# A change to a kernel

A Trainium2 kernel in Tile for eight cores. Each change is traced through the code before it is run; then its result is given, and at the end why.

## The inputs

From the reference program:

~~~python
kernel_name = 'mk_flamingo_gated_d1_seqx_r4_6d0349'
~~~

The reference program's inputs, by name, type and shape, before any split over the cores:

~~~text
x: bfloat16 [4, 512, 256]
ctx_1024: bfloat16 [4, 1024, 256]
g_xattn: bfloat16 [1]
g_ffn: bfloat16 [1]
L0_xattn_Wq: bfloat16 [256, 256]
L0_xattn_bq: bfloat16 [256]
L0_xattn_Wk: bfloat16 [256, 256]
L0_xattn_bk: bfloat16 [256]
L0_xattn_Wv: bfloat16 [256, 256]
L0_xattn_bv: bfloat16 [256]
L0_xattn_Wo: bfloat16 [256, 256]
L0_xattn_bo: bfloat16 [256]
L0_ffn_gate_w: bfloat16 [256, 8]
L0_ffn_gate_b: bfloat16 [8]
L0_ffn_sw1: bfloat16 [1, 256, 512]
L0_ffn_sb1: bfloat16 [1, 512]
L0_ffn_sw2: bfloat16 [1, 256, 256]
L0_ffn_sb2: bfloat16 [1, 256]
L0_ffn_rw1: bfloat16 [8, 256, 512]
L0_ffn_rb1: bfloat16 [8, 512]
L0_ffn_rw2: bfloat16 [8, 256, 256]
L0_ffn_rb2: bfloat16 [8, 256]
~~~

## The kernel

This version passes the check below.

~~~python
import numpy as np
import concourse.bass as bass
from concourse import mybir
from concourse.libnrt import (
    PhysicalAddress,
    get_dma_mask_from_physical,
    logical_to_physical_core_id,
)
BF = mybir.dt.bfloat16
FP = mybir.dt.float32
FR = mybir.dt.float32r
HF = mybir.dt.float16
AF = mybir.ActivationFunctionType
ALU = mybir.AluOpType
P = 128
NE = 9
def input_shard_spec():
    return {
        "x": (("core_a", "core_b"), "hbm", None),
        "ctx_1024": (("core_a", "core_b"), None, None),
    }
def kernel(tc, ins, outs):
    nc = tc.nc
    out = outs[0].rearrange("b s d -> (b s) d")
    with (
        tc.tile_pool(name="const", bufs=1) as cp,
        tc.tile_pool(name="work", bufs=2) as wp,
        tc.tile_pool(name="ptp", bufs=4) as ptp,
        tc.tile_pool(name="ps_o", bufs=1, space=bass.MemoryType.PSUM) as ps_o,
        tc.tile_pool(name="ps_w", bufs=3, space=bass.MemoryType.PSUM) as ps_w,
        tc.manual_schedule(),
    ):
        body(tc, nc, ins, out, cp, wp, ptp, ps_o, ps_w)
def body(tc, nc, ins, out, cp, wp, ptp, ps_o, ps_w):
    ps_s = None
    def bank(shape, dt=FP):
        return ps_w.tile(shape, dt, tag="w", name="w")
    def const(shape, dt, name):
        return cp.tile(shape, dt, name=name)
    row = lambda n: ins[n].rearrange("(a b) -> a b", a=1)
    half = lambda n: ins[n].rearrange("(c p) d -> p c d", p=P)
    x_sb = const([P, 2, 256], BF, "x_sb")
    ctx = const([P, 8, 256], BF, "ctx")
    wn = {n: const([P, 2, 256], BF, "wn_" + n) for n in ("Wk", "Wq", "Wv", "Wo")}
    xs = ins["x"][0].rearrange("(h p) d -> p h d", p=P)
    cs = ins["ctx_1024"][0].rearrange("(k p) d -> p k d", p=P)
    nc.sync.dma_start(out=x_sb[:, 0, :], in_=xs[:, 0, :])
    nc.scalar.dma_start(out=wn["Wk"][:], in_=half("L0_xattn_Wk"))
    nc.sync.dma_start(out=ctx[:, 0:2, :], in_=cs[:, 0:2, :])
    nc.scalar.dma_start(out=wn["Wq"][:], in_=half("L0_xattn_Wq"))
    nc.sync.dma_start(out=ctx[:, 2:4, :], in_=cs[:, 2:4, :])
    nc.sync.dma_start(out=ctx[:, 4:8, :], in_=cs[:, 4:8, :])
    nc.sync.dma_start(out=wn["Wv"][:], in_=half("L0_xattn_Wv"))
    nc.sync.dma_start(out=x_sb[:, 1, :], in_=xs[:, 1, :])
    nc.sync.dma_start(out=wn["Wo"][:], in_=half("L0_xattn_Wo"))
    nc.scalar.preload_act_table(AF.Exp)
    ident32 = const([P, P], FP, "ident32")
    ident = const([P, P], BF, "ident")
    identh = const([P, P], HF, "identh")
    hm8 = const([P, 8], FP, "hm8")
    hm = const([P, 4], FP, "hm")
    nc.gpsimd.memset(ident32[:], 1.0)
    nc.gpsimd.affine_select(out=ident32[:], in_=ident32[:], compare_op=ALU.is_equal, fill=0.0, base=0, pattern=[[-1, P]], channel_multiplier=1)
    idle = const([P, 512], BF, "idle")
    nc.vector.memset(idle[:], 0.0)
    brow = const([P, 3, 256], BF, "brow")
    nc.vector.memset(brow[:], 0.0)
    nc.gpsimd.dma_start(out=brow[0:1, 0, :], in_=row("L0_xattn_bq"))
    nc.gpsimd.dma_start(out=brow[0:1, 1, :], in_=row("L0_xattn_bv"))
    nc.gpsimd.memset(hm8[:], 1.0)
    nc.gpsimd.affine_select(out=hm8[:], in_=hm8[:], compare_op=ALU.is_ge, fill=0.0, base=0, pattern=[[-16, 8]], channel_multiplier=1)
    nc.gpsimd.affine_select(out=hm8[:], in_=hm8[:], compare_op=ALU.is_ge, fill=0.0, base=15, pattern=[[16, 8]], channel_multiplier=-1)
    nc.gpsimd.tensor_tensor(hm[:], hm8[:, 0:4], hm8[:, 4:8], op=ALU.add)
    mhalf = const([P, 1], FP, "mhalf")
    nc.vector.memset(mhalf[:], -0.5)
    ebase = const([P, 8], FP, "ebase")
    nc.vector.memset(ebase[:], float(np.e))
    nc.vector.tensor_copy(ident[:], ident32[:])
    nc.vector.tensor_copy(identh[:], ident32[:])
    V = const([P, 8, 16, 17], BF, "V")
    nc.vector.memset(V[:, :, :, 16:17], 1.0)
    b1_pad = const([P, 512], BF, "b1_pad")
    b2_pad = const([P, 256], BF, "b2_pad")
    nc.vector.memset(b1_pad[:], 0.0)
    nc.vector.memset(b2_pad[:], 0.0)
    one0 = lambda n: ident[:, 0:1].to_broadcast([P, n])
    gts = const([P, 2], BF, "gts")
    gateb = const([P, 8], BF, "gateb")
    gatew = const([P, 2, 8], BF, "gatew")
    w1 = const([P, 2, NE, 512], BF, "w1")
    w2 = const([P, 2, NE, 256], BF, "w2")
    nc.sync.dma_start(out=brow[0:1, 2, :], in_=row("L0_xattn_bo"))
    nc.sync.dma_start(out=gts[:, 0:1], in_=row("g_xattn").to_broadcast([P, 1]))
    nc.sync.dma_start(out=gts[:, 1:2], in_=row("g_ffn").to_broadcast([P, 1]))
    nc.sync.dma_start(out=gateb[:], in_=row("L0_ffn_gate_b").to_broadcast([P, 8]))
    nc.sync.dma_start(out=gatew[:], in_=ins["L0_ffn_gate_w"].rearrange("(c p) e -> p c e", p=P))
    nc.sync.dma_start(out=b1_pad[0:8, :], in_=ins["L0_ffn_rb1"][:, :])
    nc.sync.dma_start(out=b1_pad[8:9, :], in_=ins["L0_ffn_sb1"][:, :])
    nc.sync.dma_start(out=b2_pad[0:8, :], in_=ins["L0_ffn_rb2"][:, :])
    nc.sync.dma_start(out=b2_pad[8:9, :], in_=ins["L0_ffn_sb2"][:, :])
    for c in range(2):
        nc.sync.dma_start(out=w1[:, c, 8, :], in_=ins["L0_ffn_sw1"][0][c * P:(c + 1) * P, :])
    for c in range(2):
        nc.sync.dma_start(out=w1[:, c, 0:8, :], in_=ins["L0_ffn_rw1"][:, c * P:(c + 1) * P, :].rearrange("e p f -> p e f"))
    for c in range(2):
        nc.sync.dma_start(out=w2[:, c, 8, :], in_=ins["L0_ffn_sw2"][0][c * P:(c + 1) * P, :])
        nc.sync.dma_start(out=w2[:, c, 0:8, :], in_=ins["L0_ffn_rw2"][:, c * P:(c + 1) * P, :].rearrange("e p f -> p e f"))
    def norm_a(src):
        st = wp.tile([P, 6], FP, tag="st", name="st")
        mv = wp.tile([P, 2], FP, tag="mv", name="mv")
        ve = wp.tile([P, 1], FP, tag="ve", name="ve")
        rs = wp.tile([P, 1], FP, tag="rs", name="rs")
        nc.vector.bn_stats(st[:], src)
        nc.vector.bn_aggr(mv[:], st[:])
        nc.vector.tensor_scalar(ve[:], mv[:, 1:2], 1e-5, None, op0=ALU.add)
        nc.gpsimd.tensor_tensor(rs[:], ve[:], mhalf[:], op=ALU.pow)
        return mv, rs
    def norm_b(src, dst, mr):
        nc.vector.tensor_scalar(dst, src, mr[0][:, 0:1], mr[1][:], op0=ALU.subtract, op1=ALU.mult)
    wT = {n: const([P, 2, 256], BF, "wT_" + n) for n in ("Wk", "Wq", "Wv")}
    woR = const([P, 2, 256], FR, "woR")
    ctxT = const([P, 2, 1024], BF, "ctxT")
    KT = const([P, 2, 1024], BF, "KT")
    QX = const([P, 2, 2, 4, P], BF, "QX")
    xn = const([P, 2, 256], HF, "xn")
    xnT = const([P, 2, 2, P], HF, "xnT")
    def t_weight(n, copy, pt=None):
        pt = bank([P, 2, 256], BF) if pt is None else pt
        for o in range(2):
            for c in range(2):
                nc.tensor.transpose(pt[:, c, o * P:(o + 1) * P], wn[n][:, o, c * P:(c + 1) * P], ident[:])
        copy(wT[n][:] if n in wT else woR[:], pt[:])
    def t_ctx(k0, k1, copy, pt=None):
        n = (k1 - k0) * P
        pt = bank([P, 2, n], BF) if pt is None else pt
        for c in range(2):
            for k in range(k0, k1):
                nc.tensor.transpose(pt[:, c, (k - k0) * P:(k - k0 + 1) * P], ctx[:, k, c * P:(c + 1) * P], ident[:])
        copy(ctxT[:, :, k0 * P:k1 * P], pt[:])
    Nx = {}
    def t_x(h):
        Nx[h] = norm_a(x_sb[:, h, :])
    def t_x1(h):
        norm_b(x_sb[:, h, :], xn[:, h, :], Nx[h])
    def t_x2(h):
        pt = bank([P, 2, P], HF)
        for c in range(2):
            nc.tensor.transpose(pt[:, c, :], xn[:, h, c * P:(c + 1) * P], identh[:])
        nc.vector.tensor_copy(xnT[:, h, :, :], pt[:])
    def proj_k(m, k0, k1, copy):
        n = (k1 - k0) * P
        pk = bank([P, n])
        for c in range(2):
            nc.tensor.matmul(pk[:], lhsT=wT["Wk"][:, c, m * P:(m + 1) * P], rhs=ctxT[:, c, k0 * P:k1 * P], start=c == 0, stop=c == 1)
        copy(KT[:, m, k0 * P:k1 * P], pk[:])
    Qp = {}
    def proj_q(m, hv, key=0):
        pq = Qp[m, hv, key] = bank([P, P])
        nc.tensor.matmul(pq[:], lhsT=brow[:, 0, m * P:(m + 1) * P], rhs=one0(P), start=True, stop=False)
        for c in range(2):
            nc.tensor.matmul(pq[:], lhsT=wT["Wq"][:, c, m * P:(m + 1) * P], rhs=xnT[:, hv, c, :], start=False, stop=c == 1)
    def expand_q(m, hv, hs, key=0, act=False):
        for h in hs:
            if act:
                nc.scalar.activation(QX[:, m, hv, h, :], Qp[m, hv, key][:], AF.Copy, scale=hm[:, h:h + 1])
            else:
                nc.vector.tensor_scalar(QX[:, m, hv, h, :], Qp[m, hv, key][:], hm[:, h:h + 1], None, op0=ALU.mult)
    def proj_v(k2, copy):
        pv = bank([P, 2, 256])
        for i in range(2):
            kt = 2 * k2 + i
            for c in range(2):
                nc.tensor.matmul(pv[:, i, :], lhsT=ctxT[:, c, kt * P:(kt + 1) * P], rhs=wT["Wv"][:, c, :], start=c == 0, stop=c == 1)
        copy(
            V[:, 2 * k2:2 * k2 + 2, :, 0:16].rearrange("p a h d -> p (a h) d"),
            pv[:].rearrange("p a (h d) -> p (a h) d", d=16))
    def order(g):
        hv, r = divmod(g, 16)
        pair, r = divmod(r, 4)
        m, i = divmod(r, 2)
        return hv, m, 2 * pair + i
    Sb, Pb, Ob = {}, {}, {}
    def score(g):
        hv, m, kt = order(g)
        S = Sb[g] = ps_s.tile([P, 2, 4, P], FP, tag="S", name="S")
        for i in range(2):
            r = slice(64 * i, 64 * i + 64)
            nc.tensor.matmul(S[:, i, :, :], lhsT=KT[r, m, kt * P:(kt + 1) * P], rhs=QX[r, m, hv, :, :], start=True, stop=True, tile_position=(64 * i, 0))
    def expo(g):
        Pb[g] = ptp.tile([P, 8, P], BF, tag="pt", name="pt")
        nc.scalar.activation(Pb[g][:], Sb.pop(g)[:].rearrange("p a b q -> p (a b) q"), AF.Exp, scale=0.25)
    def pv(g):
        hv, m, kt = order(g)
        if g % 16 == 0:
            Ob[hv] = ps_o.tile([P, 16, 17], FP, tag="O", name="O")
        O, pt = Ob[hv], Pb.pop(g)
        for h in range(8):
            head = m * 8 + h
            nc.tensor.matmul(O[:, head, :], lhsT=pt[:, h, :], rhs=V[:, kt, head, :], start=g % 16 == 0 and h == 0, stop=kt == 7, skip_group_check=True)
    tg = const([P, 2], FP, "tg")
    D = [dict() for _ in range(2)]
    dv_copy = nc.vector.tensor_copy
    ac_copy = nc.scalar.copy
    b1c = const([P, 4, NE], FP, "b1c")
    hb1 = const([P, 2, NE], FP, "hb1")
    bvB = const([P, 2, P], FR, "bvB")
    def bias_cols():
        pb = bank([P, 4, NE])
        for f in range(4):
            nc.tensor.matmul(pb[:, f, :], lhsT=b1_pad[:, f * P:(f + 1) * P], rhs=ident[:, 0:NE], start=True, stop=True)
        nc.vector.tensor_copy(b1c[:], pb[:])
        nc.vector.tensor_scalar(hb1[:], pb[:, 0:2, :], 0.5, None, op0=ALU.mult)
        pv_ = bank([P, 2, P])
        for c in range(2):
            nc.tensor.matmul(pv_[:, c, :], lhsT=brow[:, 1, c * P:(c + 1) * P], rhs=one0(P), start=True, stop=True)
        nc.vector.tensor_copy(bvB[:], pv_[:])
    def out_a(hv):
        O = Ob[hv]
        rc = wp.tile([P, 16], FP, tag="rc", name="rc")
        nc.vector.reciprocal(rc[:], O[:, :, 16])
        at = D[hv]["at"] = wp.tile([P, 16, 16], FP, tag="at", name="at")
        nc.vector.tensor_tensor(at[:], O[:, :, 0:16], rc[:].unsqueeze(2).to_broadcast([P, 16, 16]), op=ALU.mult)
    def out_b(hv):
        pa = bank([P, 2, P])
        for c in range(2):
            nc.tensor.transpose(pa[:, c, :], D[hv]["at"][:, 8 * c:8 * c + 8, :].rearrange("p h d -> p (h d)"), ident32[:])
        aT = D[hv]["aT"] = wp.tile([P, 2, P], FR, tag="aT", name="aT")
        dv_copy(aT[:], pa[:])
    def out_c0(hv):
        po = D[hv]["po"] = bank([P, 256])
        nc.tensor.matmul(po[:], lhsT=one0(P), rhs=brow[:, 2, :], start=True, stop=False)
        for c in range(2):
            nc.tensor.matmul(po[:], lhsT=bvB[:, c, :], rhs=woR[:, c, :], start=False, stop=False)
    def out_c(hv):
        po = D[hv]["po"]
        for c in range(2):
            nc.tensor.matmul(po[:], lhsT=D[hv]["aT"][:, c, :], rhs=woR[:, c, :], start=False, stop=c == 1)
        x1 = D[hv]["x1"] = wp.tile([P, 256], FP, tag="x1", name="x1")
        nc.vector.scalar_tensor_tensor(x1[:], po[:], tg[:, 0:1], x_sb[:, hv, :], op0=ALU.mult, op1=ALU.add)
        D[hv]["mr"] = norm_a(x1[:])
    def out_c2(hv):
        xn2 = D[hv]["xn2"] = wp.tile([P, 256], HF, tag="xn2", name="xn2")
        norm_b(D[hv]["x1"][:], xn2[:], D[hv]["mr"])
    def out_d(hv):
        px = bank([P, 2, P], HF)
        for c in range(2):
            nc.tensor.transpose(px[:, c, :], D[hv]["xn2"][:, c * P:(c + 1) * P], identh[:])
        xT = D[hv]["xT"] = wp.tile([P, 2, P], HF, tag="xT", name="xT")
        dv_copy(xT[:], px[:])
    def gate_a(hv):
        xT = D[hv]["xT"]
        pg = bank([P, 8])
        for c in range(2):
            nc.tensor.matmul(pg[:], lhsT=xT[:, c, :], rhs=gatew[:, c, :], start=c == 0, stop=c == 1)
        lg = wp.tile([P, 8], FP, tag="lg", name="lg")
        nc.vector.tensor_tensor(lg[:], pg[:], gateb[:], op=ALU.add)
        m8 = wp.tile([P, 8], FP, tag="m8", name="m8")
        nc.vector.max(m8[:], lg[:])
        ld = wp.tile([P, 8], FP, tag="ld", name="ld")
        nc.vector.tensor_scalar(ld[:], lg[:], m8[:, 0:1], None, op0=ALU.subtract)
        ex = wp.tile([P, 8], FP, tag="ex", name="ex")
        nc.gpsimd.tensor_tensor(ex[:], ebase[:], ld[:], op=ALU.pow)
        mk = wp.tile([P, 8], FP, tag="mk", name="mk")
        nc.vector.tensor_scalar(mk[:], lg[:], m8[:, 1:2], None, op0=ALU.is_ge)
        D[hv].update(ex=ex, mk=mk)
    def gate_b(hv):
        ex, mk = D[hv]["ex"], D[hv]["mk"]
        sm = wp.tile([P, 1], FP, tag="sm", name="sm")
        nc.vector.tensor_reduce(sm[:], ex[:], axis=mybir.AxisListType.X, op=ALU.add)
        rm = wp.tile([P, 1], FP, tag="rm", name="rm")
        nc.vector.reciprocal(rm[:], sm[:])
        cw = cws[hv]
        nc.vector.scalar_tensor_tensor(cw[:, 0:8], ex[:], rm[:], mk[:], op0=ALU.mult, op1=ALU.mult)
    def gate_c(hv):
        cw = cws[hv]
        cwB = D[hv]["cwB"] = wp.tile([P, 8, P], BF, tag="cwB", name="cwB")
        for q in range(2):
            pb = bank([P, 4, P])
            for e in range(4):
                nc.tensor.matmul(pb[:, e, :], lhsT=cw[:, 4 * q + e:4 * q + e + 1].to_broadcast([P, P]), rhs=ident[:], start=True, stop=True)
            (ac_copy if hv else dv_copy)(cwB[:, 4 * q:4 * q + 4, :], pb[:])
        pw = bank([NE, P], BF)
        nc.tensor.transpose(pw[:], cw[:], ident[:])
        nc.vector.tensor_copy(cwT[hv][0:NE, :], pw[:])
    cws = [const([P, NE], BF, "cw%d" % i) for i in range(2)]
    cwT = [const([P, P], BF, "cwT%d" % i) for i in range(2)]
    H = [const([P, NE, 2, P], BF, "H%d" % i) for i in range(2)]
    yo = [const([P, 256], BF, "yo%d" % i) for i in range(2)]
    AB = {}
    def up(e, hv, ab=None):
        ab = AB[e, hv] = bank([P, 4, P]) if ab is None else ab
        for f in range(4):
            for c in range(2):
                nc.tensor.matmul(ab[:, f, :], lhsT=w1[:, c, e, f * P:(f + 1) * P], rhs=D[hv]["xT"][:, c, :], start=c == 0, stop=c == 1)
    def act(e, hv):
        act_1(e, hv)
        act_2(e, hv)
    def act_1(e, hv):
        ab = AB[e, hv]
        sg = wp.tile([P, 2, P], BF, tag="sg", name="sg")
        th = wp.tile([P, 2, P], BF, tag="th", name="th")
        for f in range(2):
            nc.scalar.activation(th[:, f, :], ab[:, f, :], AF.Tanh, bias=hb1[:, f, e:e + 1], scale=0.5)
        nc.gpsimd.tensor_scalar(sg[:], th[:], 0.5, 0.5, op0=ALU.mult, op1=ALU.add)
        if e < 8:
            cb = D[hv]["cwB"][:, e:e + 1, :].to_broadcast([P, 2, P])
            nc.vector.tensor_tensor(sg[:], sg[:], cb, op=ALU.mult)
        ss = D[hv]["ss", e] = wp.tile([P, 2, P], BF, tag="ss", name="ss")
        for f in range(2):
            nc.vector.scalar_tensor_tensor(ss[:, f, :], ab[:, f, :], b1c[:, f, e:e + 1], sg[:, f, :], op0=ALU.add, op1=ALU.mult)
    def act_2(e, hv):
        ab, ss = AB.pop((e, hv)), D[hv]["ss", e]
        for f in range(2):
            nc.vector.scalar_tensor_tensor(H[hv][:, e, f, :], ab[:, 2 + f, :], b1c[:, 2 + f, e:e + 1], ss[:, f, :], op0=ALU.add, op1=ALU.mult)
    def act_s(e, hv):
        ab = AB[e, hv]
        sg = D[hv]["sg", e] = wp.tile([P, 2, P], BF, tag="sgs", name="sg", bufs=4)
        for f in range(2):
            nc.scalar.activation(sg[:, f, :], ab[:, f, :], AF.Silu, bias=b1c[:, f, e:e + 1])
    def act_h(e, hv):
        ab, sg = AB.pop((e, hv)), D[hv]["sg", e]
        for f in range(2):
            nc.vector.scalar_tensor_tensor(H[hv][:, e, f, :], ab[:, 2 + f, :], b1c[:, 2 + f, e:e + 1], sg[:, f, :], op0=ALU.add, op1=ALU.mult)
    def act_w(e, hv, eng=None):
        cb = D[hv]["cwB"][:, e:e + 1, :].to_broadcast([P, 2, P])
        (eng or nc.vector).tensor_tensor(H[hv][:, e], H[hv][:, e], cb, op=ALU.mult)
    def down(hv, es, last=False):
        y = D[hv]["y"]
        for e in es:
            for f in range(2):
                nc.tensor.matmul(y[:], lhsT=H[hv][:, e, f, :], rhs=w2[:, f, e, :], start=False, stop=last and e == es[-1] and f == 1)
    def down_start(hv):
        y = D[hv]["y"] = ps_o.tile([P, 256], FP, tag="O", name="y") if hv == 0 else bank([P, 256])
        nc.tensor.matmul(y[:], lhsT=cwT[hv][:], rhs=b2_pad[:], start=True, stop=False)
    def finish(hv):
        nc.vector.scalar_tensor_tensor(yo[hv][:], D[hv]["y"][:], tg[:, 1:2], D[hv]["x1"][:], op0=ALU.mult, op1=ALU.add)
    ps_cm = tc.tile_pool(name="ps_s", bufs=2, space=bass.MemoryType.PSUM)
    ps_s = ps_cm.__enter__()
    junk = ps_o.tile([P, 512], FP, tag="O", name="junk")
    for _ in range(5):
        nc.tensor.matmul(junk[:], lhsT=idle[:, 0:P], rhs=idle[:], start=True, stop=True)
    pa = ps_s.tile([P, 2, 2, 512], BF, tag="S", name="pa")
    pb = ps_s.tile([P, 2, 2, 512], BF, tag="S", name="pb")
    sub = lambda t, i: t[:, i].rearrange("p a n -> p (a n)")[:, 0:512].rearrange("p (c n) -> p c n", c=2)
    t_x(0)
    t_weight("Wk", ac_copy, sub(pa, 0))
    t_x1(0)
    t_ctx(0, 2, dv_copy, sub(pb, 0))
    t_weight("Wq", ac_copy)
    t_x2(0)
    proj_k(0, 0, 2, ac_copy)
    proj_q(0, 0)
    proj_q(0, 0, 1)
    expand_q(0, 0, (0, 1))
    expand_q(0, 0, (2, 3), key=1, act=True)
    score(0)
    score(1)
    proj_q(1, 0)
    proj_k(1, 0, 2, dv_copy)
    expand_q(1, 0, range(4))
    t_weight("Wv", dv_copy)
    t_ctx(2, 4, dv_copy)
    recv = const([P, 2, 8, 256], BF, "recv")
    nc.gpsimd.memset(recv[:], 0.0)
    for hv in range(2):
        nc.gpsimd.memset(cwT[hv][:], 0.0)
        nc.gpsimd.memset(cws[hv][:, 8:9], 1.0)
    fill = {g: [] for g in range(33)}
    add = lambda g, f, *a, **k: fill[g].append(lambda: f(*a, **k))
    add(0, proj_v, 0, dv_copy)
    add(0, proj_k, 0, 2, 4, dv_copy)
    add(1, proj_k, 1, 2, 4, dv_copy)
    add(2, t_ctx, 4, 6, dv_copy)
    add(2, proj_v, 1, dv_copy)
    add(3, proj_k, 0, 4, 6, dv_copy)
    add(4, proj_k, 1, 4, 6, dv_copy)
    add(5, t_ctx, 6, 8, dv_copy)
    add(6, proj_v, 2, dv_copy)
    add(7, proj_k, 0, 6, 8, dv_copy)
    add(8, proj_k, 1, 6, 8, dv_copy)
    add(9, proj_v, 3, dv_copy)
    add(3, t_x, 1)
    add(5, t_x1, 1)
    add(6, t_x2, 1)
    add(9, proj_q, 0, 1)
    add(9, expand_q, 0, 1, range(4))
    add(11, proj_q, 1, 1)
    add(11, expand_q, 1, 1, range(4))
    add(12, lambda: nc.scalar.activation(tg[:], gts[:], AF.Tanh))
    add(12, t_weight, "Wo", dv_copy)
    add(14, bias_cols)
    add(16, out_a, 0)
    add(17, out_b, 0)
    add(16, out_c0, 0)
    add(18, out_c, 0)
    add(20, out_c2, 0)
    add(21, out_d, 0)
    add(22, gate_a, 0)
    add(24, gate_b, 0)
    add(25, gate_c, 0)
    for g, e in ((22, 8), (24, 0), (26, 1), (27, 2), (29, 3), (30, 4)):
        add(g, up, e, 0)
        add(g + (3 if e == 0 else 2), act_1, e, 0)
        if e != 4:
            add(g + (3 if e == 0 else 2), act_2, e, 0)
    for g in range(32):
        expo(g)
        if g + 2 < 32:
            score(g + 2)
        if g:
            pv(g - 1)
        for f in fill[g]:
            f()
    pv(31)
    out_c0(1)
    out_a(1)
    ps_cm.__exit__(None, None, None)
    with tc.tile_pool(name="ps_t", bufs=4, space=bass.MemoryType.PSUM, reuse_waits="tile") as ps_t:
        def up_w(e, hv):
            ab = AB[e, hv] = ps_t.tile([P, 4, P], FP, tag="t", name="t")
            up(e, hv, ab)
        up_w(5, 0)
        for f in fill[32]:
            f()
        nc.scalar.preload_act_table(AF.Silu)
        act_s(5, 0)
        out_b(1)
        act_2(4, 0)
        up_w(6, 0)
        act_s(6, 0)
        out_c(1)
        act_h(5, 0)
        up_w(7, 0)
        act_s(7, 0)
        out_c2(1)
        act_w(5, 0, nc.gpsimd)
        act_h(6, 0)
        down_start(0)
        down(0, [8, 0, 1, 2, 3])
        out_d(1)
        gate_a(1)
        act_w(6, 0, nc.gpsimd)
        act_h(7, 0)
        act_w(7, 0, nc.gpsimd)
        for e in (8, 0, 1):
            up_w(e, 1)
            act_s(e, 1)
            act_h(e, 1)
        gate_b(1)
        up_w(2, 1)
        act_s(2, 1)
        act_h(2, 1)
        up(3, 1)
        gate_c(1)
        act_s(3, 1)
        act_h(3, 1)
        down(0, [4, 5, 6, 7], True)
        act_w(0, 1)
        act_w(1, 1, nc.gpsimd)
        up_w(4, 1)
        act_s(4, 1)
        act_h(4, 1)
        act_w(2, 1)
        act_w(3, 1, nc.gpsimd)
        up_w(5, 1)
        act_s(5, 1)
        act_h(5, 1)
        act_w(4, 1, nc.gpsimd)
        finish(0)
        down_start(1)
        down(1, [8, 0])
        up_w(6, 1)
        act_s(6, 1)
        act_h(6, 1)
        act_w(5, 1)
        up_w(7, 1)
        act_s(7, 1)
        act_w(6, 1)
        act_h(7, 1)
        act_w(7, 1)
        down(1, [1, 2, 3, 4, 5, 6, 7], True)
        finish(1)
    groups = [list(range(8))]
    with tc.collective(replica_groups=groups, shared_outs=[recv[:]], sems=2) as cc:
        for arm in tc.SwitchCoreId([mybir.EngineType.Pool]):
            rank = arm.logical % 8
            base = arm.logical - rank
            root = logical_to_physical_core_id(base, arm.node_id_4)
            pa = PhysicalAddress.from_phys(root, node_id=arm.node_id_4)
            if not rank:
                cc.wait_entry_barrier(synchronizes=[recv[:]])
            for hv in range(2):
                if rank:
                    cc.remote_dma(
                        recv[:, hv, rank, :], yo[hv][:],
                        remote_sem=cc.sems[hv], pid=pa.pnc, routing_id=pa.rid,
                        dma_engine_mask=get_dma_mask_from_physical(int(arm) % 128, root))
                else:
                    total = sum(
                        bin(get_dma_mask_from_physical(logical_to_physical_core_id(base + r, arm.node_id_4), root)).count("1")
                        for r in range(1, 8))
                    cc.wait_inc(cc.sems[hv], total, acquire=[recv[:]])
    ov = out.rearrange("(r h p) d -> h p r d", r=8, h=2)
    for hv in range(2):
        nc.sync.dma_start(out=ov[hv][:, 0, :], in_=yo[hv][:])
        nc.sync.dma_start(out=ov[hv][:, 1:8, :], in_=recv[:, hv, 1:8, :])
~~~

## The check

Each version is built for the chip and then run in the instruction-level simulator with its race detector on. The run must end, and the outputs must be finite and agree with the reference within bounds. A version can fail by a data race, a semaphore race, a deadlock, NaN or inf, wrong values, a read of memory that it has not written, or a refusal by the build. The simulator fills memory that was never written with NaN and refuses most reads of bytes that still belong to an earlier tile. Tile gives a tile its slot at its first write; tiles of one tag take their slots in the order in which the code first writes them, while other ready work may be reordered; a deadlock over slots is found when the kernel is built.

## Change 1, to the kernel above

~~~diff
--- before.py
+++ after.py
@@ -63,7 +63,7 @@
     nc.gpsimd.affine_select(out=ident32[:], in_=ident32[:], compare_op=ALU.is_equal, fill=0.0, base=0, pattern=[[-1, P]], channel_multiplier=1)
     idle = const([P, 512], BF, "idle")
     nc.vector.memset(idle[:], 0.0)
-    brow = const([P, 3, 256], BF, "brow")
+    brow = const([P, 4, 256], BF, "brow")
     nc.vector.memset(brow[:], 0.0)
     nc.gpsimd.dma_start(out=brow[0:1, 0, :], in_=row("L0_xattn_bq"))
     nc.gpsimd.dma_start(out=brow[0:1, 1, :], in_=row("L0_xattn_bv"))
@@ -85,14 +85,13 @@
     nc.vector.memset(b2_pad[:], 0.0)
     one0 = lambda n: ident[:, 0:1].to_broadcast([P, n])
     gts = const([P, 2], BF, "gts")
-    gateb = const([P, 8], BF, "gateb")
     gatew = const([P, 2, 8], BF, "gatew")
     w1 = const([P, 2, NE, 512], BF, "w1")
     w2 = const([P, 2, NE, 256], BF, "w2")
     nc.sync.dma_start(out=brow[0:1, 2, :], in_=row("L0_xattn_bo"))
     nc.sync.dma_start(out=gts[:, 0:1], in_=row("g_xattn").to_broadcast([P, 1]))
     nc.sync.dma_start(out=gts[:, 1:2], in_=row("g_ffn").to_broadcast([P, 1]))
-    nc.sync.dma_start(out=gateb[:], in_=row("L0_ffn_gate_b").to_broadcast([P, 8]))
+    nc.sync.dma_start(out=brow[0:1, 3, 0:8], in_=row("L0_ffn_gate_b"))
     nc.sync.dma_start(out=gatew[:], in_=ins["L0_ffn_gate_w"].rearrange("(c p) e -> p c e", p=P))
     nc.sync.dma_start(out=b1_pad[0:8, :], in_=ins["L0_ffn_rb1"][:, :])
     nc.sync.dma_start(out=b1_pad[8:9, :], in_=ins["L0_ffn_sb1"][:, :])
@@ -249,11 +248,10 @@
         dv_copy(xT[:], px[:])
     def gate_a(hv):
         xT = D[hv]["xT"]
-        pg = bank([P, 8])
-        for c in range(2):
-            nc.tensor.matmul(pg[:], lhsT=xT[:, c, :], rhs=gatew[:, c, :], start=c == 0, stop=c == 1)
-        lg = wp.tile([P, 8], FP, tag="lg", name="lg")
-        nc.vector.tensor_tensor(lg[:], pg[:], gateb[:], op=ALU.add)
+        lg = bank([P, 8])
+        nc.tensor.matmul(lg[:], lhsT=one0(P), rhs=brow[:, 3, 0:8], start=True, stop=False)
+        for c in range(2):
+            nc.tensor.matmul(lg[:], lhsT=xT[:, c, :], rhs=gatew[:, c, :], start=False, stop=c == 1)
         m8 = wp.tile([P, 8], FP, tag="m8", name="m8")
         nc.vector.max(m8[:], lg[:])
         ld = wp.tile([P, 8], FP, tag="ld", name="ld")
@@ -278,7 +276,7 @@
             pb = bank([P, 4, P])
             for e in range(4):
                 nc.tensor.matmul(pb[:, e, :], lhsT=cw[:, 4 * q + e:4 * q + e + 1].to_broadcast([P, P]), rhs=ident[:], start=True, stop=True)
-            (ac_copy if hv else dv_copy)(cwB[:, 4 * q:4 * q + 4, :], pb[:])
+            (ac_copy if hv and q else dv_copy)(cwB[:, 4 * q:4 * q + 4, :], pb[:])
         pw = bank([NE, P], BF)
         nc.tensor.transpose(pw[:], cw[:], ident[:])
         nc.vector.tensor_copy(cwT[hv][0:NE, :], pw[:])
@@ -317,6 +315,13 @@
         sg = D[hv]["sg", e] = wp.tile([P, 2, P], BF, tag="sgs", name="sg", bufs=4)
         for f in range(2):
             nc.scalar.activation(sg[:, f, :], ab[:, f, :], AF.Silu, bias=b1c[:, f, e:e + 1])
+    def act_v(e, hv):
+        ab = AB.pop((e, hv))
+        sb = D[hv]["sb", e] = wp.tile([P, 2, P], BF, tag="sbs", name="sb", bufs=4)
+        for f in range(2):
+            nc.scalar.activation(sb[:, f, :], ab[:, 2 + f, :], AF.Identity, bias=b1c[:, 2 + f, e:e + 1])
+    def act_hv(e, hv):
+        nc.vector.tensor_tensor(H[hv][:, e], D[hv]["sb", e][:], D[hv]["sg", e][:], op=ALU.mult)
     def act_h(e, hv):
         ab, sg = AB.pop((e, hv)), D[hv]["sg", e]
         for f in range(2):
@@ -400,9 +405,8 @@
     add(25, gate_c, 0)
     for g, e in ((22, 8), (24, 0), (26, 1), (27, 2), (29, 3), (30, 4)):
         add(g, up, e, 0)
-        add(g + (3 if e == 0 else 2), act_1, e, 0)
-        if e != 4:
-            add(g + (3 if e == 0 else 2), act_2, e, 0)
+        if e not in (3, 4):
+            add(g + (3 if e == 0 else 2), act, e, 0)
     for g in range(32):
         expo(g)
         if g + 2 < 32:
@@ -414,65 +418,77 @@
     pv(31)
     out_c0(1)
     out_a(1)
+    act_1(3, 0)
     ps_cm.__exit__(None, None, None)
     with tc.tile_pool(name="ps_t", bufs=4, space=bass.MemoryType.PSUM, reuse_waits="tile") as ps_t:
         def up_w(e, hv):
             ab = AB[e, hv] = ps_t.tile([P, 4, P], FP, tag="t", name="t")
             up(e, hv, ab)
         up_w(5, 0)
-        for f in fill[32]:
-            f()
+        out_b(1)
+        act_2(3, 0)
+        up_w(6, 0)
+        out_c(1)
+        act_1(4, 0)
         nc.scalar.preload_act_table(AF.Silu)
+        up_w(7, 0)
         act_s(5, 0)
-        out_b(1)
+        act_v(5, 0)
+        act_s(6, 0)
+        act_v(6, 0)
+        act_s(7, 0)
+        act_v(7, 0)
+        out_c2(1)
         act_2(4, 0)
-        up_w(6, 0)
-        act_s(6, 0)
-        out_c(1)
-        act_h(5, 0)
-        up_w(7, 0)
-        act_s(7, 0)
-        out_c2(1)
-        act_w(5, 0, nc.gpsimd)
-        act_h(6, 0)
         down_start(0)
-        down(0, [8, 0, 1, 2, 3])
+        down(0, [8, 0, 1, 2])
         out_d(1)
         gate_a(1)
+        act_hv(5, 0)
+        act_w(5, 0, nc.gpsimd)
+        act_hv(6, 0)
         act_w(6, 0, nc.gpsimd)
-        act_h(7, 0)
-        act_w(7, 0, nc.gpsimd)
-        for e in (8, 0, 1):
-            up_w(e, 1)
-            act_s(e, 1)
-            act_h(e, 1)
+        act_hv(7, 0)
+        act_w(7, 0)
+        up_w(8, 1)
+        act_s(8, 1)
+        act_h(8, 1)
+        up_w(0, 1)
+        act_s(0, 1)
+        act_v(0, 1)
+        act_hv(0, 1)
+        up_w(1, 1)
+        act_s(1, 1)
+        act_h(1, 1)
         gate_b(1)
         up_w(2, 1)
         act_s(2, 1)
-        act_h(2, 1)
+        act_v(2, 1)
+        act_hv(2, 1)
         up(3, 1)
         gate_c(1)
         act_s(3, 1)
         act_h(3, 1)
-        down(0, [4, 5, 6, 7], True)
-        act_w(0, 1)
+        down(0, [3, 4, 5, 6, 7], True)
+        act_w(0, 1, nc.gpsimd)
         act_w(1, 1, nc.gpsimd)
         up_w(4, 1)
         act_s(4, 1)
-        act_h(4, 1)
+        act_v(4, 1)
+        act_hv(4, 1)
         act_w(2, 1)
         act_w(3, 1, nc.gpsimd)
         up_w(5, 1)
         act_s(5, 1)
         act_h(5, 1)
-        act_w(4, 1, nc.gpsimd)
+        act_w(4, 1)
         finish(0)
         down_start(1)
         down(1, [8, 0])
         up_w(6, 1)
         act_s(6, 1)
         act_h(6, 1)
-        act_w(5, 1)
+        act_w(5, 1, nc.gpsimd)
         up_w(7, 1)
         act_s(7, 1)
         act_w(6, 1)
~~~

### Trace

1. The diff, hunk by hunk.
 - `brow` grows from 3 to 4 rows of 256 BF, 512 bytes a partition.
 - `gateb` is dropped. The gate bias now arrives by DMA in `brow[0:1, 3, 0:8]`.
 - `gate_a`: `lg` becomes a "w" PSUM tile that takes a bias matmul and then two gate matmuls. The SBUF tag "lg" is gone.
 - `gate_c`: for hv=1 only q=1 is copied by ScalarE.
 - New `act_v` (Identity with bias into tag "sbs", bufs=4) and `act_hv` (SBUF product into `H`).
 - Fill list: expert 3 and expert 4 have no `act` in the loop.
 - Tail: `act_1(3, 0)` after `out_a(1)`, then `up_w(5,0)`, `out_b(1)`, `act_2(3,0)`, `up_w(6,0)`, `out_c(1)`, `act_1(4,0)` and so on. Several `act_w` calls change engine.

2. Who writes `brow` row 3 before it is read? `nc.vector.memset(brow[:], 0.0)` covers all four rows and is written before the DMA into `[0:1, 3, 0:8]`; Tile tracks that overlap. Partition 0 then holds the bias, and partitions 1 to 127 hold zero. `one0(P)` broadcasts column 0 of the identity, so only contraction row 0 is nonzero, and each output row gets the eight biases. Columns 0:8 are the only ones read. This closes.

3. The `lg` group: the bias matmul has `start=True`, then c=0 and c=1 have `start=False`, in a bank of its own. The Trainium skill's PSUM page says that the first matmul clears the bank's bits and the later ones add where the bit is set; that is this sequence. `nc.vector.max`, the subtract and the `is_ge` each take one tensor input from PSUM, which VectorE may read. The pow on gpsimd reads `ld`, which is in SBUF, so GpSimd touches no PSUM. Logits remain fp32. This is legal.

4. `act_v` and `act_hv`: ScalarE reads `ab[:, 2+f, :]` with a bias column of `b1c`, as `act_s` does with its own columns. `AB.pop` occurs once per expert: (5,0), (6,0), (7,0), (0,1), (2,1) and (4,1) go through `act_v`, the others through `act_h` or `act_2`. The product (ab2+b1)·silu is the same formula. For tag "sbs" with 4 slots, experts 5, 6 and 7 are live together, three of four, and for "sgs" the same three; `act_hv(5..7)` come before `act_s(8,1)`. No excess.

5. Are all weights applied before `down`? Experts 8, 0, 1, 2 of half 0 end in the loop. Experts 3 and 4 take their weight in `act_1`; 5, 6, 7 in `act_w` after `act_hv`. `down(0, [3, 4, 5, 6, 7], True)` comes after all of them. In half 1, `gate_c(1)` precedes every `act_w(·, 1)`, and expert 7's `act_w` precedes the last `down`. Values agree.

6. Slots of "w": `ps_w` has `bufs=3`, and each `bank` call takes one. The end of the loop by hand:
 - g=27: `act(0,0)`, then `up(2)`. Live: AB1, AB2.
 - g=28: `act(1,0)`. Live: AB2.
 - g=29: `act(2,0)`, then `up(3)`. Live: AB3.
 - g=30: `up(4)`. Live: AB3, AB4.
 - g=31: nothing in the fill now; before the change `act_1` and `act_2` of expert 3 were here.
 - After the loop `out_c0(1)` takes a bank for `po`. Live: AB3, AB4, po, which is 3 of 3.
 
7. Does anything free a slot before the next `bank`? `act_1(3, 0)` reads AB3 but does not end it: `act_2(3,0)` still reads `ab[:, 2 + f, :]`. AB4 is last read by `act_2(4,0)`, much later. `po` is last written and read in `out_c(1)`. `up_w(5,0)` takes from `ps_t`, another pool. The next "w" tile is `pa` in `out_b(1)`, written before `act_2(3,0)`. It is a fourth live tile on three slots.

8. Follow the cycle. The TensorE transposes into `pa` need a slot; the earliest to end is AB3, at `act_2(3,0)` on VectorE. On VectorE the written order is the rest of `act_1(3,0)`, then `dv_copy(aT[:], pa[:])`, then `act_2(3,0)`. The copy waits on the transposes, the transposes wait on `act_2`, and `act_2` stands behind the copy. The other two slots do not help: `out_c(1)` needs `aT`, made by that copy, and `act_2(4,0)` is behind `out_c(1)` and `act_1(4,0)`.

9. Could the scheduler lift `act_2(3,0)` over the copy, since its data are ready? The kernel enters `tc.manual_schedule()`, and its hand-placed fill steps indicate that order on an engine is the written one. In the version before, the same count gave AB4, po, pa: exactly three, with expert 3 ended at g=31. If ready work may pass a blocked copy here, the cycle dissolves, since `act_2(3,0)` needs only AB3, `b1c` and `ss`. The printed lines do not define that call further.

10. Remaining "w" places: `px`, `lg`, AB(3,1), the two `pb`, `pw` and `y` of half 1 stay within three at a time, because each is copied out before the next. In `ps_t`, experts 5, 6, 7 take three of four slots, and `act_v` ends each. Tag "O" is free for `y` after `out_a(1)`. Tag "ss" holds experts 3 and 4 in two slots. These all fit.

11. Weighing: arithmetic, initialisation, operand legality and the other tags close. The one fault found is the fourth "w" tile in `out_b(1)` while AB3, AB4 and `po` are held, with its release behind its own reader on VectorE. With written order kept, this is certain and is met when the kernel is built, as a deadlock over slots. The residual doubt is reordering under the manual schedule. The forecast is a deadlock.

Verdict before the run: it deadlocks (chance of passing: 27 in 100).

### Result

The version deadlocked.

~~~text
concourse.bass_interp.DeadlockException: Deadlock detected!
Tile w_1001 (needed by I-1002, InstMatmult from kernel.py::225) is waiting for a slot of tag 'w' (without tag= or offset=, a tile's tag is its name) of pool 'ps_w' (bufs=3); all of that tag's slots are held by w_925, w_944, w_971.
If the tiles on a line above must be live at the same time, raise bufs= for their tag or give some of them another tag.
Core 0, ins I-1003, InstMatmult from kernel.py::225 deadlocked waiting for instruction I-1002, InstMatmult from kernel.py::225 to start in instruction I-1003
Core 0, ins I-1005, InstTensorCopy from kernel.py::227 deadlocked waiting for instruction I-1002, InstMatmult from kernel.py::225 to complete in instruction I-1005
Core 0, ins I-1005, InstTensorCopy from kernel.py::227 deadlocked waiting for instruction I-1003, InstMatmult from kernel.py::225 to complete in instruction I-1005
Core 0, ins I-1006, InstTensorScalarPtr from kernel.py::312 deadlocked waiting for instruction I-1005, InstTensorCopy from kernel.py::227 to start in instruction I-1006
Core 0, ins I-1007, InstTensorScalarPtr from kernel.py::312 deadlocked waiting for instruction I-1006, InstTensorScalarPtr from kernel.py::312 to start in instruction I-1007
Core 0, ins I-1009, InstMatmult from kernel.py::292 deadlocked waiting for instruction I-1003, InstMatmult from kernel.py::225 to start in instruction I-1009
Core 0, ins I-1010, InstMatmult from kernel.py::292 deadlocked waiting for instruction I-1009, InstMatmult from kernel.py::292 to start in instruction I-1010
Core 0, ins I-1011, InstMatmult from kernel.py::292 deadlocked waiting for instruction I-1010, InstMatmult from kernel.py::292 to start in instruction I-1011
Core 0, ins I-1012, InstMatmult from kernel.py::292 deadlocked waiting for instruction I-
~~~

## Trying a fix

Step 8 found it. The message's `w_1001`, wanted by I-1002, is `pa` of `out_b(1)`; three earlier `w` tiles hold all slots. I-1006, `act_2(3, 0)`, stands behind copy I-1005. The repair must end expert 3's tile before `out_b(1)`, so `act_2(3, 0)` moves ahead.

~~~diff
--- before.py
+++ after.py
@@ -426,6 +426,6 @@
             up(e, hv, ab)
         up_w(5, 0)
+        act_2(3, 0)
         out_b(1)
-        act_2(3, 0)
         up_w(6, 0)
         out_c(1)
~~~

With `act_2(3, 0)` first, its inputs come only from earlier work, and `out_b(1)` finds expert 4's tile and `po` beside one free slot: three of three. `po` and `pa` end by `out_c(1)`, and expert 4 ends before `out_d(1)`. Later counts in `ps_t`, `sbs` and `sgs` stay within four. What remains is a fault behind the deadlock, such as a PSUM operand of `max` or a changed logit rounding; neither looks likely. Chance of passing: 88 in 100.

The patched version passed the check.

The run confirms that the deadlock is gone and that the outputs agree with the reference in the simulator; the patched version was not run on a chip. The patch cures the fault and keeps the change: expert 3's `act_1` and `act_2` stay out of the loop. It gives up one placement, since on VectorE the copy into `aT` now follows expert 3's last products. The hunks of the change passed together, so none is proven alone. The "must" above is too strict: by the same count, `out_c0(1)` written after `act_2(3, 0)` would also leave `out_b(1)` a slot, though that was not run.

## Why change 1 failed

A tile's slot comes back only after its last use, read or write. When all slots of a tag are held, at least one of the tiles that hold them must be able to end without waiting for work that needs the new tile; here none could. The message supports both halves: it names the slots as held, and it shows VectorE keeping the written order.

Before the change, expert 3's `act_1` and `act_2` both ran at g=31, so `out_b(1)` had a slot left.

On a chip. The build stops while the instructions are being ordered, so no program exists and nothing reaches a chip.

The trace in hindsight. The forecast of a deadlock was right, and steps 6 to 8 decided it. Step 10 is false in its reason "because each is copied out before the next": `up(3, 1)` takes its `w` tile before `gate_c(1)`, and `act_s(3, 1)` and `act_h(3, 1)` read it only after, so it is live beside the two `pb` and `pw`. Its count still stands, since that tile and the two `pb` make three and `pw` can follow once the first `pb` is copied out; the patched version has the same lines.

The doubt in step 9, whether ready work may pass the blocked copy under `tc.manual_schedule()`, is settled here by the message: the ready `act_2(3, 0)` waited behind it. The trace named no second fault, and the patched version showed none in the check.

To carry over. When a change moves the last read of a pool tile past a later allocation of the same tag, recount the live tiles at that allocation. If they fill the slots, check that at least one of them can end without waiting, through engine order or data, for work that needs the new tile.
